# A change to a kernel

A Trainium2 kernel in raw Bass. Each change is traced through the code before it is run; then its result is given, and at the end why.

## The inputs

From the reference program:

~~~python
kernel_name = 'mk_flamingo_gated_d1_seqx_r8_3654a6'
~~~

The reference program's inputs, by name, type and shape:

~~~text
x: float32 [8, 128, 256]
ctx_2048: float32 [8, 128, 256]
g_xattn: float32 [1]
g_ffn: float32 [1]
L0_xattn_w: float32 [256]
L0_xattn_u: float32 [256]
L0_ffn_SU_ug: float32 [256]
L0_ffn_SU_dp: float32 [1024]
L0_ffn_Wscale_ug: float32 [2048]
L0_ffn_Wscale_dp: float32 [256]
L0_ffn_W_up: float32 [1024, 256]
L0_ffn_W_gate: float32 [1024, 256]
L0_ffn_W_down: float32 [256, 1024]
~~~

## The kernel

This version passes the check below. Parts that the changes do not touch are left out, as marked.

~~~python
from contextlib import ExitStack
import concourse.bass as bass
from concourse import mybir
F32 = mybir.dt.float32
F32R = mybir.dt.float32r
ALU = mybir.AluOpType
ACT = mybir.ActivationFunctionType
P = 128
NB = 8
C = 256
INTER = 1024
CT = C // P
JT = INTER // P
GB = 2
NG = NB // GB
GT = GB * P
GROUPS = ((0,), (1,), (2,), (3,))
LAST = len(GROUPS) - 1
SLOTS = len(GROUPS) * JT
EPS = 1e-5
C_MAX, C_MIN = 56.0, -50.0
M_NEG, M_POS = 0.45, 0.05
SCALE_DP = INTER ** -0.5
V_W, V_U, V_SUG, V_SDP, V_SUP, V_SGATE, V_WDP = 0, 2, 4, 6, 14, 22, 30
NV = 32
NBANKS = 4
LAG = 5
WHOLE = (0,)
HELD = (0, 1)
RING = 4
NM = JT // 2
# ... lines 32 to 38 stand in the diff
    3: [("m", 3)],
    4: [("fwht", 1)],
    5: [("ones", 1)],
    6: [("spread", 1)],
    12: [("fwht", 2)],
    13: [("ones", 2)],
    14: [("spread", 2)],
    19: [("fwht", 3)],
    20: [("ones", 3)],
# ... lines 48 to 55 stand in the diff
    2: [("m_hi", 2), ("x_hi", 1)],
    3: [("w_hi", 7), ("m_hi", 3), ("square", 1)],
    6: [("f_hi", 1)],
    7: [("exp_block", (("recip", 2),))],
    11: [("x_hi", 2), ("square", 2)],
    14: [("f_hi", 2), ("exp_block", (("recip", 3),))],
    18: [("x_hi", 3), ("square", 3)],
# ... lines 63 to 69 stand in the diff
    0: [("mix_num", 1), ("m_lo", 1), ("estimate", 1)],
    1: [("newton", 1)],
    2: [("x1", 1), ("w_lo", 4), ("m_lo", 2), ("x_lo", 1), ("w_lo", 6), ("scan_a", 2)],
    4: [("var", 1), ("m_lo", 3), ("f_copy", 1)],
    6: [("f_scaled", 1), ("f_lo", 1), ("mix_den", 2), ("av", 2), ("scan_av", 2), ("mix_num", 2)],
# ... lines 75 to 79 left out
    14: [("scan_av", 3), ("error", 3), ("mix_num", 3)],
    16: [("estimate", 3), ("newton", 3)],
    17: [("x1", 3)],
    18: [("x_lo", 3)],
    20: [("f_copy", 3)],
    21: [("var", 3)],
# ... lines 86 to 92 stand in the diff
    8: [("sum", 2)],
    10: [("rstd2", 2)],
    15: [("sum", 3)],
    19: [("rstd2", 3)],
# ... lines 97 to 103 left out
def width(q):
    return GT * len(GROUPS[group(q)])
# ... lines 106 to 121 left out
def build(nc, x, xt, ct, rows, consts, gates, steps, weights, w_down, out):
    with ExitStack() as stack:
        def sb(name, shape, dt=F32):
            return stack.enter_context(nc.sbuf_tensor(name, shape, dt))
        def bank(name):
            return stack.enter_context(nc.psum_tensor(name, [P, 512], F32))
        def sem(name):
            return stack.enter_context(nc.semaphore(name))
        X = sb("X", [P, NB, C])
        XT = sb("XT", [P, NG, CT, GT])
        V = sb("V", [P, NG, CT, GB, P])
        VR = sb("VR", [CT, P])
        CV = sb("CV", [P, 3 * P + NV])
        GATES = sb("GATES", [P, 2])
        STEP = sb("STEP", [32 + CT, CT, GT])
        STEPR = sb("STEPR", [P, CT, GT], F32R)
# ... lines 138 to 144 stand in the diff
        GG = sb("GG", [P, CT, CT, P], F32R)
        AT = sb("AT", [P, CT, CT, P], F32R)
        D0 = sb("D0", [P, CT, GB, P])
        ALPHA = sb("ALPHA", [P, JT])
        WN = sb("WN", [P, 2, JT, C])
        WTH = sb("WTH", [P, 2, JT, CT, P], F32R)
        WTL = sb("WTL", [P, 2, JT, CT, P], F32R)
# ... lines 152 to 157 left out
        MV1 = sb("MV1", [P, NB, 2])
        VE1, RS1 = (sb(n, [P, NB]) for n in ("VE1", "RS1"))
        EA = sb("EA", [P, NG - len(HELD), CT, GB, P])
        SQ = sb("SQ", [P, CT * GT + 1])
        SP_ = sb("SP_", [P, CT * GT + 1])
        DEN, R0 = (sb(n, [P, 2, CT, GB, P]) for n in ("DEN", "R0"))
# ... lines 164 to 166 left out
        FX_COPY = sb("FXC", [P, CT, GT])
        VE2, RS2 = (sb(n, [P, GB]) for n in ("VE2", "RS2"))
        YS = sb("YS", [P, CT, GB, P])
        AT2 = sb("AT2", [P, CT, CT, P])
        FN = sb("FN", [P, CT, GT])
        FH = sb("FH", [P, NG, CT, GT], F32R)
        FL = sb("FL", [P, NG, CT, GT], F32R)
        S = sb("S", [P, RING * GT])
# ... lines 175 to 178 left out
        OD = bank("OD")
        KZ = bank("KZ")
        FX = bank("FX")
        VB = bank("VB")
        HAD, IDENT, HN, VT = CV[:, 0:P], CV[:, P:2 * P], CV[:, 2 * P:3 * P], CV[:, 3 * P:3 * P + NV]
        x_in = [sem(f"x{i}_in") for i in range(3)]
        xt_in = [sem(f"xt{i}_in") for i in range(3)]
        ctx_in = [sem(f"ctx{i}_in") for i in range(3)]
        const_in, gate_in, row_in, step_in, stored = (sem(n) for n in ("const_in", "gate_in", "row_in", "step_in", "stored"))
        down_in = [sem(f"down{h}_in") for h in range(2)]
        w_in = {(m, h): sem(f"w{m}{h}_in") for m in range(2) for h in range(2)}
        step_clear, plus_clear, pads, d_clear, half, ones_set = (sem(n) for n in (
            "step_clear", "plus_clear", "pads", "d_clear", "half", "ones_set"))
        tanh_gate, decay_low, decay_exp, c_ready, m_ready, ratio_ready, decay_set, alpha, outs = (sem(n) for n in (
            "tanh_gate", "decay_low", "decay_exp", "c_ready", "m_ready", "ratio_ready", "decay_set", "alpha", "outs"))
        signs, wplus, steps_r, centers, at_ready = (sem(n) for n in (
            "signs", "wplus", "steps_r", "centers", "at_ready"))
        filled, m_full, m_hi, m_left, w_full, w_hi, w_left, ni_ready = (sem(n) for n in (
            "filled", "m_full", "m_hi", "m_left", "w_full", "w_hi", "w_left", "ni_ready"))
        by_dve, by_pool, by_act = ({n: sem(f"{n}_{e}") for n in SHARED} for e in ("dve", "pool", "act"))
        stats1, mv1, ve1, rstd1, k_turned, a_ready = (sem(n) for n in ("stats1", "mv1", "ve1", "rstd1", "k_turned", "a_ready"))
        scanned_a, scanned_v, den_ready, av_ready, num_ready = (sem(n) for n in ("scanned_a", "scanned_v", "den_ready", "av_ready", "num_ready"))
# ... lines 201 to 207 stand in the diff
            return min(g, 2)
        def total(g, t):
            if g == LAST:
                return (OD, KZ)[(g + t) % 2][:, 0:GT * len(GROUPS[g])]
            return (OD, KZ)[g % 2][:, t * GT:(t + 1) * GT]
# ... lines 213 to 221 left out
        def gate_part(q):
            return fill(("up", q))[:, 0:GT] if width(q) == GT else fill(("gate", q))[:, :]
        def up_part(q):
            return fill(("up", q))[:, GT:2 * GT] if width(q) == GT else fill(("up", q))[:, :]
        def wait_bank_free(eng, item):
            n = INDEX[item] - NBANKS
            if n >= 0:
                kind, k = FILLS[n]
                if kind == "up":
                    eng.wait_ge(h_ready, k + 1)
                elif kind == "gate":
                    eng.wait_ge(silu_ready, k + 1)
                else:
                    wait_shared(eng, kind + "_lo", k)
        def wait_shared(eng, name, *items):
            for on, done in ((ON_DVE, by_dve), (ON_POOL, by_pool), (ON_ACT, by_act)):
                counts = [on[name].index(n) + 1 for n in items if n in on[name]]
                if counts:
                    eng.wait_ge(done[name], max(counts))
        def w_part(tile, n):
            m, j = n % 2, 2 * (n // 2)
            return tile[:, m, j:j + 2, :, :].rearrange("p j t q -> p (j t q)")
        def n_part(n):
            return WN[:, n % 2, 2 * (n // 2):2 * (n // 2) + 2, :].rearrange("p j c -> p (j c)")
        def m_part(tile, a):
            return tile[:, 2 * a:2 * a + 2, :].rearrange("p j c -> p (j c)")
        def exps(g):
            if g in HELD:
                return OD[:, :].rearrange("p (t b q) -> p t b q", t=CT, b=GB)
# ... lines 251 to 260 stand in the diff
            return tile.rearrange("p t b q -> p (t b) q")
        def normalise(eng, g, done):
            eng.wait_ge(rstd1, g + 1)
            for b in range(GB):
                n = GB * g + b
                i = eng.tensor_scalar(X[:, n, :], X[:, n, :], MV1[:, n, 0:1], RS1[:, n:n + 1], ALU.subtract, ALU.mult)
# ... lines 267 to 276 stand in the diff
            eng.tensor_tensor(lanes(DEN[:, g % 2, :, :, :]), lanes(DEN[:, g % 2, :, :, :]), lanes(R0[:, g % 2, :, :, :]), ALU.mult).then_inc(done, 1)
        def split_weight(eng, n, done):
            eng.wait_ge(w_hi, W_HI.index(n) + 1)
            src = fill(("w", n))[:, :] if n in W_FULL else n_part(n)
            eng.tensor_tensor(w_part(WTL, n), src, w_part(WTH, n).bitcast(F32), ALU.subtract).then_inc(done, 1)
        def split_x1(eng, g, done):
            eng.wait_ge(x_hi, X_HI.index(g) + 1)
            if X_HI.index(g):
                eng.wait_ge(f_full, g)
            eng.tensor_tensor(XL[:, :, :], XT[:, g, :, :], XH[:, :, :].bitcast(F32), ALU.subtract).then_inc(done, 1)
        def fly(eng, n, done):
            level, h, sign = n // 4, n // 2 % 2, n % 2
            half = slice(h * JT // 2, (h + 1) * JT // 2)
            if level == 2:
                wait_shared(eng, "fly", 4 + sign, 6 + sign, 4 + 2 * h, 5 + 2 * h)
                eng.tensor_tensor(m_part(DB, n - 8), m_part(DN, sign), m_part(DN, 2 + sign), ALU.subtract if h else ALU.add).then_inc(done, 1)
            elif level:
                wait_shared(eng, "fly", 2 * h, 2 * h + 1)
                s, d = (a[:, half, :].rearrange("p (two r) c -> p two (r c)", two=2) for a in (DB, DN))
                eng.tensor_tensor(d[:, sign, :], s[:, 0, :], s[:, 1, :], ALU.subtract if sign else ALU.add).then_inc(done, 1)
            else:
                eng.wait_ge(down_in[h], 16)
                s, d = (a[:, half, :].rearrange("p (i two) c -> p i two c", two=2) for a in (DN, DB))
                eng.tensor_tensor(d[:, :, sign, :], s[:, :, 0, :], s[:, :, 1, :], ALU.subtract if sign else ALU.add).then_inc(done, 1)
        def rest_of_h(eng, q, done):
            n = width(q)
            eng.wait_ge(h_hi, q + 1)
            eng.tensor_tensor(HL[:, q % JT, 0:n], ring(H, q), HH[:, q % JT, 0:n].bitcast(F32), ALU.subtract).then_inc(done, 1)
        def wait_rest_of_h(eng, q):
            if q in LATE:
                eng.wait_ge(h_lo_late, LATE.index(q) + 1)
            else:
                eng.wait_ge(h_lo, q + 1)
        block = stack.enter_context(nc.Block())
        @block.sync
        def _(sp):
            def load_x(i):
                b = slice(GB * i, GB * (i + 1) if i < 2 else NB)
                sp.dma_start(X[:, b, :], x[:, b, :]).then_inc(x_in[i], 16)
            def load_xt(i):
                g = slice(i, i + 1 if i < 2 else NG)
                sp.dma_start(XT[:, g, :, :], xt[:, g, :, :]).then_inc(xt_in[i], 16)
            def load_ctx(i):
                g = slice(i, i + 1 if i < 2 else NG)
                sp.dma_start(V[:, g, :, :, :], ct[:, g, :, :, :]).then_inc(ctx_in[i], 16)
            def load_w(m, h):
                j = slice(h * JT // 2, (h + 1) * JT // 2)
                sp.dma_start(WN[:, m, j, :], weights[:, m, j, :]).then_inc(w_in[m, h], 16)
            def load_down(h):
                j = slice(h * JT // 2, (h + 1) * JT // 2)
# ... lines 327 to 333 stand in the diff
            load_w(0, 0)
            load_xt(0)
            load_w(1, 0)
            load_down(1)
# ... lines 338 to 344 left out
            for g in range(LAST):
                sp.wait_ge(out_ready, CT * (g + 1))
                sp.dma_start(out[:, g, :, :], XT[:, g, :, :]).then_inc(stored, 16)
            for t in range(CT):
                sp.wait_ge(out_ready, CT * LAST + t + 1)
                sp.dma_start(out[:, GROUPS[LAST][0]:NG, t, :], XT[:, GROUPS[LAST][0]:NG, t, :]).then_inc(stored, 16)
            sp.wait_ge(stored, 16 * (LAST + CT))
        @block.gpsimd
        def _(pool):
            pool.memset(NHALF[:, :], -0.5).then_inc(half, 1)
            pool.memset(STEPR[:, :, :].bitcast(F32), 0.0).then_inc(step_clear, 1)
            pool.memset(WPLUS[:, :].bitcast(F32), 0.0).then_inc(plus_clear, 1)
            pool.memset(D0[:, :, :, 1:P], 1.0).then_inc(d_clear, 1)
            pool.memset(D0[:, :, :, 0:1], 0.0).then_inc(d_clear, 1)
            pool.memset(SQ[:, 0:1], 0.0).then_inc(pads, 1)
            pool.memset(SP_[:, 0:1], 0.0).then_inc(pads, 1)
            pool.memset(MEAN[:, :].bitcast(F32), 1.0 / C).then_inc(ones_set, 1)
# ... lines 362 to 370 stand in the diff
                elif name == "steps":
# ... lines 372 to 382 stand in the diff
                    normalise(pool, g, by_pool["norm1"])
                elif name == "w_lo":
                    split_weight(pool, g, by_pool["w_lo"])
                elif name == "av":
                    multiply_values(pool, g, by_pool["av"])
                elif name == "error":
# ... lines 389 to 396 left out
                elif name == "sum":
                    pool.wait_ge(squared, CT + g)
                    pool.tensor_tensor(FSQ[:, 0, :], FSQ[:, 0, :], FSQ[:, 1, :], ALU.add).then_inc(summed, 1)
# ... lines 400 to 402 left out
                        rest_of_h(pool, q, h_lo)
                for name, g in POOL_STAGES.get(q, []):
                    stage(name, g)
        @block.scalar
# ... lines 407 to 422 stand in the diff
                    act.wait_ge(const_in, 16)
                    for o in range(CT):
                        for t in range(CT):
# ... lines 426 to 441 stand in the diff
                        wait_shared(act, "error", g - 2)
                    act.activation(R0[:, g % 2, :, :, :], DEN[:, g % 2, :, :, :], ACT.Ln).then_inc(ln_ready, 1)
                    act.wait_ge(ln_ready, g + 1)
                    act.activation(R0[:, g % 2, :, :, :], R0[:, g % 2, :, :, :], ACT.Exp, scale=-1.0).then_inc(r0_ready, 1)
                elif name == "exp_block":
                    act.preload_act_table_set("natural_log_exp_and_others")
# ... lines 448 to 450 left out
                elif name == "w_hi":
# ... lines 452 to 457 left out
                    act.activation(w_part(WTH, g), src, ACT.Copy).then_inc(w_hi, 1)
                elif name == "w_lo":
                    act.wait_ge(w_left, W_REST.index(g) + 1)
                    act.activation(w_part(WTL, g), fill(("w", g))[:, :], ACT.Copy).then_inc(by_act["w_lo"], 1)
                elif name == "m_hi":
                    act.wait_ge(m_full, M_FULL.index(g) + 1)
                    act.activation(m_part(MH, g), fill(("m", g))[:, :], ACT.Copy).then_inc(m_hi, 1)
                elif name == "m_lo":
                    act.wait_ge(m_left, M_REST.index(g) + 1)
                    act.activation(m_part(ML, g), fill(("m", g))[:, :], ACT.Copy).then_inc(by_act["m_lo"], 1)
                elif name == "x_hi":
                    act.wait_ge(x1_ready, g + 1)
# ... lines 470 to 486 left out
                elif name == "f_hi":
                    for t in range(CT):
                        act.wait_ge(f_scaled, CT * g + t + 1)
                        act.activation(FH[:, g, t, :], FN[:, t, :], ACT.Copy).then_inc(f_hi, 1)
            def hi(q):
                n = width(q)
                act.wait_ge(h_ready, q + 1)
                act.activation(HH[:, q % JT, 0:n], ring(H, q), ACT.Copy).then_inc(h_hi, 1)
            def gate(q):
# ... lines 496 to 500 left out
                act.wait_ge(filled, FILLED["up" if width(q) == GT else "gate", q])
                act.activation(ring(S, q), gate_part(q), ACT.Silu, scale=VT[:, V_SGATE + j:V_SGATE + j + 1]).then_inc(silu_ready, 1)
# ... lines 503 to 511 left out
        def _(dve):
            def setup_rows():
                dve.wait_ge(row_in, 16)
                dve.tensor_scalar(NEGW[:, :], VR[:, :], 0.0, -1.0, ALU.max, ALU.mult).then_inc(wplus, 1)
                dve.wait_ge(wplus, 1)
                dve.wait_ge(plus_clear, 1)
                dve.tensor_copy(WPLUS[0:CT, :], NEGW[:, :]).then_inc(wplus, 1)
                dve.wait_ge(const_in, 16)
# ... lines 520 to 548 stand in the diff
                    dve.tensor_scalar(OUTS[:, :], VT[:, V_WDP:V_WDP + CT], TG[:, 1:2], None, ALU.mult).then_inc(outs, 1)
                elif name == "center":
                    dve.wait_ge(centers, 1)
                    for o in range(CT):
                        dve.tensor_tensor(AT[:, o, :, :], GG[:, o, :, :].bitcast(F32),
                                          FX[:, o * P:(o + 1) * P].unsqueeze(1).broadcast_to([P, CT, P]), ALU.subtract).then_inc(at_ready, 1)
                elif name == "stats1":
                    dve.wait_ge(x_in[arrival(g)], 16)
                    for n in range(GB * g, GB * (g + 1)):
                        dve.bn_stats(BS1[:, n, :], X[:, n, :]).then_inc(stats1, 1)
                    dve.wait_ge(stats1, (g + 1) * GB)
# ... lines 560 to 565 stand in the diff
                    multiply_values(dve, g, by_dve["av"])
                elif name == "scan_a":
                    dve.wait_ge(decay_set, CT)
# ... lines 569 to 575 stand in the diff
                    dve.wait_ge(pads, 2)
# ... lines 577 to 595 stand in the diff
                                                     in1=states(SP_)[:, t, :, :], op0=ALU.mult, op1=ALU.add)
                    i.then_inc(num_ready, 1)
                elif name == "error":
                    reciprocal_error(dve, g, by_dve["error"])
                elif name == "estimate":
                    dve.wait_ge(r0_ready, g + 1)
                    dve.wait_ge(num_ready, g + 1)
                    dve.tensor_tensor(lanes(values(g)), lanes(values(g)), lanes(R0[:, g % 2, :, :, :]), ALU.mult).then_inc(y0_ready, 1)
# ... lines 604 to 613 stand in the diff
                        dve.wait_ge(f_full, 1)
                    xg = XT[:, g, :, :].rearrange("p t (b q) -> p (t b) q", q=P)
                    dve.scalar_tensor_tensor(out=xg, in0=lanes(mixed(g)), scalar=TG[:, 0:1], in1=xg, op0=ALU.mult, op1=ALU.add).then_inc(x1_ready, 1)
                elif name == "x_lo":
                    split_x1(dve, g, by_dve["x_lo"])
                elif name == "f_copy":
                    dve.wait_ge(squared, CT + g)
                    if g:
                        dve.wait_ge(f_scaled, CT * g)
                    dve.tensor_copy(FX_COPY[:, :, :], FX[:, :].rearrange("p (t n) -> p t n", t=CT)).then_inc(f_copied, 1)
                elif name == "var":
                    dve.wait_ge(v_full, g + 1)
                    if g:
                        dve.wait_ge(rstd2, g)
                    dve.tensor_scalar(VE2[:, :], VB[:, 0:GB], EPS * C, None, ALU.add).then_inc(v_eps, 1)
# ... lines 629 to 641 stand in the diff
                elif name == "w_lo":
                    split_weight(dve, g, by_dve["w_lo"])
                elif name == "m_lo":
                    dve.wait_ge(m_hi, M_HI.index(g) + 1)
                    dve.tensor_tensor(m_part(ML, g), fill(("m", g))[:, :], m_part(MH, g).bitcast(F32), ALU.subtract).then_inc(by_dve["m_lo"], 1)
            def out_of(g, t):
                xg = XT[:, GROUPS[g][0]:GROUPS[g][-1] + 1, t, :]
                dve.wait_ge(down_full, g + 1 if g < LAST else LAST + 1 + t)
                dve.scalar_tensor_tensor(out=xg, in0=total(g, t).rearrange("p (g n) -> p g n", n=GT), scalar=OUTS[:, t:t + 1], in1=xg,
                                         op0=ALU.mult, op1=ALU.add).then_inc(out_ready, 1)
            def hidden(q):
                j, n = q % JT, width(q)
                dve.wait_ge(silu_ready, q + 1)
                if n > GT:
                    dve.wait_ge(filled, FILLED["up", q])
                if q == 0:
                    dve.wait_ge(alpha, 1)
# ... lines 659 to 661 left out
                dve.scalar_tensor_tensor(out=ring(H, q), in0=ring(S, q), scalar=ALPHA[:, j:j + 1], in1=up_part(q),
                                         op0=ALU.mult, op1=ALU.mult).then_inc(h_ready, 1)
# ... lines 664 to 676 left out
        def _(pe):
            def stage(name, g):
                if name == "keys":
# ... lines 680 to 701 stand in the diff
                    for t in range(CT):
                        i = pe.matmul(FX[:, 0:CT * P].rearrange("p (o q) -> p o q", o=CT), MEAN[:, :], GG[:, :, t, :], start=(t == 0), stop=(t == CT - 1))
                    i.then_inc(centers, 1)
                elif name == "m":
                    item = ("m", g)
                    wait_bank_free(pe, item)
                    pe.wait_ge(const_in, 16)
                    if g in SUMMED:
                        wait_shared(pe, "fly", 8 + g)
                        a = pe.matmul(fill(item)[:, :], HAD, m_part(DB, g), start=True, stop=False, skip_group_check=True)
                    else:
                        wait_shared(pe, "fly", *(4 + 2 * i + g % 2 for i in range(2)))
# ... lines 714 to 718 left out
                elif name == "m_rest":
                    pe.wait_ge(m_hi, M_HI.index(g) + 1)
                    pe.wait_ge(ni_ready, 1)
                    pe.matmul(fill(("m", g))[:, :], NI[:, :], m_part(MH, g), start=False, stop=True, skip_group_check=True).then_inc(m_left, 1)
                elif name == "w":
                    item, m, j = ("w", g), g % 2, 2 * (g // 2)
                    wait_bank_free(pe, item)
                    pe.wait_ge(const_in, 16)
# ... lines 727 to 731 left out
                elif name == "w_rest":
                    pe.wait_ge(w_hi, W_HI.index(g) + 1)
                    pe.wait_ge(ni_ready, 1)
                    pe.matmul(fill(("w", g))[:, :], NI[:, :], w_part(WTH, g), start=False, stop=True, skip_group_check=True).then_inc(w_left, 1)
                elif name == "fwht_x":
                    pe.wait_ge(at_ready, CT)
                    pe.wait_ge(xt_in[0], 16)
                    for t in range(CT):
                        for o in range(CT):
                            pe.matmul(FX[:, o * GT:(o + 1) * GT], AT[:, o, t, :].bitcast(F32), XT[:, g, t, :],
                                      start=(o == t == 0), stop=False, skip_group_check=True)
                elif name == "fwht":
                    if g:
                        pe.wait_ge(f_copied, g)
# ... lines 746 to 753 stand in the diff
                    elif g in WHOLE:
                        pe.wait_ge(x1_ready, g + 1)
                        for t in range(CT):
                            for o in range(CT):
                                i = pe.matmul(FX[:, o * GT:(o + 1) * GT], AT[:, o, t, :].bitcast(F32), XT[:, g, t, :],
                                              start=(o == t == 0), stop=(t == CT - 1), skip_group_check=True)
# ... lines 760 to 769 left out
                elif name == "ones":
                    pe.wait_ge(ones_set, 2)
                    if g:
                        pe.wait_ge(f_scaled, CT * g)
# ... lines 774 to 776 left out
                    else:
                        for t in range(CT):
                            pe.wait_ge(squared, t + 1)
                            for b in range(GB):
                                i = pe.matmul(VB[:, b:b + 1], FSQ[:, t, b * P:(b + 1) * P], ONES[:, 0:1], start=(t == b == 0), stop=(t == CT - 1),
                                              skip_group_check=True)
                    i.then_inc(v_full, 1)
                elif name == "spread":
                    pe.wait_ge(rstd2, g + 1)
                    for b in range(GB):
# ... lines 787 to 836 stand in the diff
                for k, (m, h) in enumerate(((MH, HH), (ML, HH), (MH, HL))):
                    a = pe.matmul(total(g, t), m[:, j, t * P:(t + 1) * P], h[:, j, 0:n],
                                  start=(j == 0 and k == 0 and (t == 0 or g == LAST)), stop=(j == JT - 1 and k == 2), skip_group_check=True)
                if j == JT - 1 and (t == CT - 1 or g == LAST):
                    a.then_inc(down_full, 1)
            def down(q):
                g, j = divmod(q, JT)
                wait_rest_of_h(pe, q)
                if q < JT and j % 2 == 0:
                    wait_shared(pe, "m_lo", j // 2)
                for t in range(CT):
                    if j == 0 and (t == 0 or g == LAST):
                        user = g - 2 + t
# ... lines 850 to 856 stand in the diff
            for q in range(-1, SLOTS):
                if q >= 0:
                    up(q)
# ... lines 860 to 877 left out
def kernel(**inputs):
# ... lines 879 to 886 left out
    steps = np.kron(np.eye(CT, dtype=np.float32), np.tile(np.arange(P, dtype=np.float32), GB))
# ... lines 888 to 908 left out
~~~

## The check

Each version is built for the chip and then run in the instruction-level simulator with its race detector on. The run must end, and the outputs must be finite and agree with the reference within bounds. A version can fail by a data race, a semaphore race, a deadlock, NaN or inf, wrong values, a read of memory that it has not written, or a refusal by the build. The simulator fills memory that was never written with NaN and refuses most reads of bytes that still belong to an earlier tile. The race detector takes semaphore waits and drains, with what follows from them, as order. Queue order serves between TensorE's matmuls and transposes, except in the row-tile case below; on another engine it does not order a compute instruction's write after an earlier compute instruction's read, whatever the distance. It also counts as data races, when nothing orders them, two engines on one PSUM bank and 32-partition quadrant, reads included; two matmuls from different row tiles of one tiling mode into one bank and quadrant; and two Pool instructions in which different Q7 cores both read or both write the same 16 partitions, the cores being counted from each operand's start partition. A wait on an engine's compute instruction covers its earlier compute instructions. Most reads of SBUF or PSUM bytes last written under another tensor's name are refused, padding included.

## Change 1, to the kernel above

~~~diff
--- before.py
+++ after.py
@@ -32,7 +32,7 @@
 SUMMED = (2,3)
 LATE = (SLOTS - 1,)
 PE_STAGES = {
-    -1: [("warm", 18), ("keys", 0), ("center", 0), ("w", 0), ("keys", 1), ("w_rest", 0), ("w", 1), ("w", 2), ("fwht_x", 0),
+    -1: [("keys", 0), ("center", 0), ("w", 0), ("keys", 1), ("w_rest", 0), ("w", 1), ("w", 2), ("fwht_x", 0),
         ("w_rest", 1), ("fwht", 0), ("w", 3), ("ones", 0), ("w_rest", 2), ("m", 0), ("spread", 0), ("w_rest", 3), ("keys", 2)],
     0: [("keys", 3), ("m", 1)],
     2: [("m", 2)],
@@ -48,8 +48,8 @@
     22: [("spread", 3)],
 }
 ACT_STAGES = {
-    -1: [("setup", 0), ("decay", 0), ("keys", 0), ("signs", 0), ("recip", 0), ("w_hi", 0), ("w_hi", 1), ("gated", 0), ("w_lo", 0),
-        ("keys", 1), ("square", 0), ("w_hi", 2), ("w_hi", 3), ("w_hi", 4), ("w_lo", 1), ("recip", 1), ("f_hi", 0), ("keys", 2),
+    -1: [("setup", 0), ("tanh", 0), ("signs", 0), ("decay", 0), ("ratio", 0), ("keys", 0), ("recip", 0), ("w_hi", 0), ("w_hi", 1), ("gated", 0), ("w_lo", 0),
+        ("keys", 1), ("square", 0), ("w_hi", 2), ("w_hi", 3), ("w_hi", 4), ("w_lo", 1), ("recip", 1), ("keys", 2),
         ("w_lo", 2), ("w_hi", 5), ("w_lo", 3), ("m_hi", 0), ("keys", 3)],
     0: [("m_hi", 1)],
     1: [("w_hi", 6)],
@@ -63,7 +63,7 @@
     22: [("f_hi", 3)],
 }
 DVE_STAGES = {
-    -1: [("stats1", 0), ("setup_rows", 0), ("norm1", 0), ("setup_shift", 0), ("stats1", 1), ("scan_a", 0), ("mix_den", 0), ("norm1", 1),
+    -1: [("stats1", 0), ("setup_rows", 0), ("norm1", 0), ("alpha", 0), ("stats1", 1), ("scan_a", 0), ("mix_den", 0), ("norm1", 1),
         ("av", 0), ("scan_av", 0), ("center", 0), ("mix_num", 0), ("estimate", 0), ("newton", 0), ("stats1", 2), ("stats1", 3),
         ("scan_a", 1), ("outs", 0), ("var", 0), ("mix_den", 1), ("f_copy", 0), ("norm1", 2), ("f_scaled", 0), ("norm1", 3), ("f_lo", 0),
         ("fly", 5), ("fly", 7), ("x1", 0), ("av", 1), ("m_lo", 0), ("scan_av", 1)],
@@ -86,7 +86,7 @@
     22: [("f_scaled", 3), ("f_lo", 3)],
 }
 POOL_STAGES = {
-    -1: [("rstd1", 0), ("steps", 0), ("decay", 0), ("rstd1", 1), ("fly", 0), ("error", 0), ("fly", 1), ("fly", 3), ("fly", 2),
+    -1: [("steps", 0), ("rstd1", 0), ("setup_shift", 0), ("rstd1", 1), ("fly", 0), ("error", 0), ("fly", 1), ("fly", 3), ("fly", 2),
         ("fly", 6), ("fly", 4), ("rstd1", 2), ("rstd2", 0), ("rstd1", 3), ("fly", 10), ("fly", 11), ("error", 1), ("w_lo", 5)],
     1: [("sum", 1), ("w_lo", 7), ("rstd2", 1)],
     4: [("error", 2)],
@@ -138,7 +138,8 @@
         NEGW = sb("NEGW", [CT, P])
         WPLUS = sb("WPLUS", [P, P], F32R)
         TG = sb("TG", [P, 2])
-        DEC, DECAY, SUMU, CUR, RATIO, MPOS, NEGM, OUTS = (sb(n, [P, CT]) for n in ("DEC", "DECAY", "SUMU", "CUR", "RATIO", "MPOS", "NEGM", "OUTS"))
+        DEC, DECAY, SUMU, CUR, RATIO, MPOS, MNEG, NEGM, OUTS = (
+            sb(n, [P, CT]) for n in ("DEC", "DECAY", "SUMU", "CUR", "RATIO", "MPOS", "MNEG", "NEGM", "OUTS"))
         NHALF = sb("NHALF", [P, GB])
         ONES = sb("ONES", [P, P])
         MEAN = sb("MEAN", [P, P], F32R)
@@ -201,7 +202,7 @@
         ln_ready, r0_ready, y0_ready, y_ready = (sem(n) for n in ("ln_ready", "r0_ready", "y0_ready", "y_ready"))
         x1_ready, x_hi, f_full, squared, summed, v_full, v_eps, rstd2, spread, at2_ready = (sem(n) for n in (
             "x1_ready", "x_hi", "f_full", "squared", "summed", "v_full", "v_eps", "rstd2", "spread", "at2_ready"))
-        f_copied, f_scaled, f_hi, f_lo = (sem(n) for n in ("f_copied", "f_scaled", "f_hi", "f_lo"))
+        f_copied, f_scaled, f_first, f_hi, f_lo = (sem(n) for n in ("f_copied", "f_scaled", "f_first", "f_hi", "f_lo"))
         silu_ready, h_ready, h_hi, h_lo, h_lo_late, down_full, out_ready = (sem(n) for n in (
             "silu_ready", "h_ready", "h_hi", "h_lo", "h_lo_late", "down_full", "out_ready"))
         def arrival(g):
@@ -251,10 +252,14 @@
             return EA[:, g - len(HELD), :, :, :]
         def values(g):
             if g in HELD:
-                return OD[:, :].rearrange("p (t b q) -> p t b q", t=CT, b=GB)
+                return (OD if g else VB)[:, :].rearrange("p (t b q) -> p t b q", t=CT, b=GB)
             return V[:, g, :, :, :]
+        def keys(g, t):
+            return (VB if g == 0 and t else KZ)[:, t * GT:(t + 1) * GT]
         def mixed(g):
             return YS[:, :, :, :] if g == 0 else values(g)
+        def scans(tile, g):
+            return 2 * (g + 1) + (CT - 1 if tile is SQ else 0)
         def states(tile):
             return tile[:, 0:CT * GT].rearrange("p (t b q) -> p t b q", t=CT, b=GB)
         def lanes(tile):
@@ -267,10 +272,9 @@
             i.then_inc(done, 1)
         def multiply_values(eng, g, done):
             eng.wait_ge(ctx_in[arrival(g)], 16)
-            if g in HELD:
+            eng.wait_ge(a_ready, CT * (g + 1))
+            if g in HELD and g:
                 eng.wait_ge(den_ready, g + 1)
-            else:
-                eng.wait_ge(a_ready, g + 1)
             eng.tensor_tensor(lanes(values(g)), lanes(exps(g)), lanes(V[:, g, :, :, :]), ALU.mult).then_inc(done, 1)
         def reciprocal_error(eng, g, done):
             eng.wait_ge(r0_ready, g + 1)
@@ -327,7 +331,6 @@
                 sp.dma_start(DN[:, j, :], w_down[:, j, :]).then_inc(down_in[h], 16)
             load_x(0)
             sp.dma_start(VR[:, :], rows).then_inc(row_in, 16)
-            sp.dma_start(STEP[:, :, :].rearrange("p t n -> p (t n)"), steps).then_inc(step_in, 16)
             load_x(1)
             load_ctx(0)
             load_down(0)
@@ -362,9 +365,7 @@
             pool.memset(ONES[:, :], 1.0 / C).then_inc(ones_set, 1)
             def stage(name, g):
                 if name == "rstd1":
-                    pool.wait_ge(mv1, g + 1)
                     part = slice(GB * g, GB * (g + 1))
-                    pool.tensor_scalar(VE1[:, part], MV1[:, part, 1], EPS, None, ALU.add).then_inc(ve1, 1)
                     pool.wait_ge(half, 1)
                     pool.wait_ge(ve1, g + 1)
                     pool.tensor_tensor(RS1[:, part], VE1[:, part], NHALF[:, :], ALU.pow).then_inc(rstd1, 1)
@@ -372,11 +373,18 @@
                     pool.wait_ge(step_clear, 1)
                     pool.wait_ge(step_in, 16)
                     pool.tensor_copy(STEPR[0:32 + CT, :, :], STEP[:, :, :]).then_inc(steps_r, 1)
-                elif name == "decay":
-                    pool.wait_ge(d_clear, 2)
-                    pool.wait_ge(decay_exp, 1)
-                    for t in range(CT):
-                        pool.tensor_scalar(D0[:, t, :, 1:P], D0[:, t, :, 1:P], DECAY[:, t:t + 1], None, ALU.mult).then_inc(decay_set, 1)
+                elif name == "setup_shift":
+                    pool.wait_ge(const_in, 16)
+                    pool.tensor_scalar(SUMU[:, :], VT[:, V_W:V_W + CT], 0.0, None, ALU.max).then_inc(c_ready, 1)
+                    pool.wait_ge(c_ready, 1)
+                    pool.tensor_tensor(SUMU[:, :], SUMU[:, :], VT[:, V_U:V_U + CT], ALU.add).then_inc(c_ready, 1)
+                    pool.wait_ge(c_ready, 2)
+                    pool.tensor_scalar(CUR[:, :], SUMU[:, :], C_MAX, C_MIN, ALU.min, ALU.max).then_inc(c_ready, 1)
+                    pool.wait_ge(c_ready, 3)
+                    pool.tensor_scalar(MPOS[:, :], CUR[:, :], 0.0, -M_POS, ALU.max, ALU.mult).then_inc(m_ready, 1)
+                    pool.tensor_scalar(MNEG[:, :], CUR[:, :], -M_NEG, None, ALU.mult).then_inc(m_ready, 1)
+                    pool.wait_ge(m_ready, 2)
+                    pool.tensor_tensor(NEGM[:, :], MNEG[:, :], MPOS[:, :], ALU.add).then_inc(m_ready, 1)
                 elif name == "fly":
                     fly(pool, g, by_pool["fly"])
                 elif name == "norm1":
@@ -407,16 +415,22 @@
         def _(act):
             def stage(name, g):
                 if name == "setup":
+                    act.dma_start(CV[:, :], consts).then_inc(const_in, 16)
+                    act.dma_start(STEP[:, :, :].rearrange("p t n -> p (t n)"), steps).then_inc(step_in, 16)
                     act.dma_start(GATES[:, :], gates).then_inc(gate_in, 16)
-                    act.dma_start(CV[:, :], consts).then_inc(const_in, 16)
                     act.preload_act_table_set("exp_and_others")
+                elif name == "tanh":
                     act.wait_ge(gate_in, 16)
                     act.activation(TG[:, 0:1], GATES[:, 0:1], ACT.Tanh, scale=-1.0).then_inc(tanh_gate, 1)
                     act.activation(TG[:, 1:2], GATES[:, 1:2], ACT.Tanh).then_inc(tanh_gate, 1)
-                    act.preload_act_table_set("natural_log_exp_and_others")
                 elif name == "decay":
                     act.wait_ge(decay_low, 1)
                     act.activation(DECAY[:, :], DEC[:, :], ACT.Exp).then_inc(decay_exp, 1)
+                    act.wait_ge(d_clear, 2)
+                    act.wait_ge(decay_exp, 1)
+                    for t in range(CT):
+                        act.activation(D0[:, t, :, 1:P], D0[:, t, :, 1:P], ACT.Copy, scale=DECAY[:, t:t + 1]).then_inc(decay_set, 1)
+                elif name == "ratio":
                     act.wait_ge(c_ready, 3)
                     act.activation(RATIO[:, :], CUR[:, :], ACT.Exp).then_inc(ratio_ready, 1)
                 elif name == "signs":
@@ -426,16 +440,18 @@
                             act.activation(GG[:, o, t, :], HN if o and t else HAD, ACT.Copy, scale=VT[:, V_SUG + t:V_SUG + t + 1]).then_inc(signs, 1)
                     act.activation(NI[:, :], IDENT, ACT.Copy, scale=-1.0).then_inc(ni_ready, 1)
                 elif name == "keys":
-                    act.wait_ge(k_turned, g + 1)
+                    if g == 1:
+                        act.wait_ge(den_ready, 1)
+                        wait_shared(act, "av", 0)
+                    for t in range(CT):
+                        act.wait_ge(k_turned, g + CT if g else t + 1)
+                        if g == t == 0:
+                            act.wait_ge(m_ready, 3)
+                        act.activation(exps(g)[:, t, :, :], keys(g, t).rearrange("p (b q) -> p b q", b=GB),
+                                       ACT.Exp, bias=NEGM[:, t:t + 1]).then_inc(a_ready, 1)
+                elif name == "recip":
                     if g == 0:
-                        act.wait_ge(m_ready, 2)
-                    elif g in HELD:
-                        act.wait_ge(y_ready if g == 1 else x1_ready, g)
-                    for t in range(CT):
-                        i = act.activation(exps(g)[:, t, :, :], KZ[:, t * GT:(t + 1) * GT].rearrange("p (b q) -> p b q", b=GB),
-                                           ACT.Exp, bias=NEGM[:, t:t + 1])
-                    i.then_inc(a_ready, 1)
-                elif name == "recip":
+                        act.preload_act_table_set("natural_log_exp_and_others")
                     act.wait_ge(den_ready, g + 1)
                     if g > 1:
                         act.wait_ge(y0_ready, g - 1)
@@ -520,29 +536,23 @@
                 dve.tensor_scalar(DEC[:, :], VT[:, V_W:V_W + CT], 0.0, None, ALU.min).then_inc(decay_low, 1)
                 dve.wait_ge(wplus, 2)
                 dve.tensor_tensor(WPLUS[32:32 + CT, :], NEGW[:, :], WPLUS[0:CT, :].bitcast(F32), ALU.subtract).then_inc(wplus, 1)
-            def setup_shift():
-                dve.wait_ge(const_in, 16)
-                dve.tensor_scalar(SUMU[:, :], VT[:, V_W:V_W + CT], 0.0, None, ALU.max).then_inc(c_ready, 1)
-                dve.wait_ge(c_ready, 1)
-                dve.tensor_tensor(SUMU[:, :], SUMU[:, :], VT[:, V_U:V_U + CT], ALU.add).then_inc(c_ready, 1)
-                dve.wait_ge(c_ready, 2)
-                dve.tensor_scalar(CUR[:, :], SUMU[:, :], C_MAX, C_MIN, ALU.min, ALU.max).then_inc(c_ready, 1)
-                dve.wait_ge(c_ready, 3)
-                dve.tensor_scalar(MPOS[:, :], CUR[:, :], 0.0, -M_POS, ALU.max, ALU.mult).then_inc(m_ready, 1)
-                dve.wait_ge(m_ready, 1)
-                dve.scalar_tensor_tensor(out=NEGM[:, :], in0=CUR[:, :], scalar=-M_NEG, in1=MPOS[:, :], op0=ALU.mult, op1=ALU.add).then_inc(m_ready, 1)
-                dve.scalar_tensor_tensor(out=ALPHA[:, :], in0=VT[:, V_SUP:V_SUP + JT], scalar=SCALE_DP, in1=VT[:, V_SDP:V_SDP + JT],
-                                         op0=ALU.mult, op1=ALU.mult).then_inc(alpha, 1)
             def scan(tile, g, steps, done):
-                dve.tensor_tensor_scan(tile[:, 1:CT * GT + 1], D0[:, :, :, :].rearrange("p t b q -> p (t b q)"), steps,
-                                       0.0, ALU.mult, ALU.add).then_inc(done, 1)
-                dve.wait_ge(done, 2 * g + 1)
+                n = 1 if g or tile is SP_ else CT
+                for t in range(n):
+                    if n > 1:
+                        dve.wait_ge(a_ready, t + 1)
+                    part = slice(t * CT * GT // n, (t + 1) * CT * GT // n)
+                    dve.tensor_tensor_scan(tile[:, part.start + 1:part.stop + 1], D0[:, :, :, :].rearrange("p t b q -> p (t b q)")[:, part],
+                                           steps[:, part], 0.0, ALU.mult, ALU.add).then_inc(done, 1)
+                dve.wait_ge(done, scans(tile, g) - 1)
                 dve.memset(tile[:, P:CT * GT:P], 0.0).then_inc(done, 1)
             def stage(name, g):
                 if name == "setup_rows":
                     setup_rows()
-                elif name == "setup_shift":
-                    setup_shift()
+                elif name == "alpha":
+                    dve.wait_ge(const_in, 16)
+                    dve.scalar_tensor_tensor(out=ALPHA[:, :], in0=VT[:, V_SUP:V_SUP + JT], scalar=SCALE_DP, in1=VT[:, V_SDP:V_SDP + JT],
+                                             op0=ALU.mult, op1=ALU.mult).then_inc(alpha, 1)
                 elif name == "outs":
                     dve.wait_ge(const_in, 16)
                     dve.wait_ge(tanh_gate, 2)
@@ -560,6 +570,9 @@
                     for n in range(GB * g, GB * (g + 1)):
                         i = dve.bn_aggr(MV1[:, n, :], BS1[:, n, :])
                     i.then_inc(mv1, 1)
+                    dve.wait_ge(mv1, g + 1)
+                    part = slice(GB * g, GB * (g + 1))
+                    dve.tensor_scalar(VE1[:, part], MV1[:, part, 1], EPS, None, ALU.add).then_inc(ve1, 1)
                 elif name == "norm1":
                     normalise(dve, g, by_dve["norm1"])
                 elif name == "av":
@@ -569,7 +582,8 @@
                     dve.wait_ge(pads, 2)
                     if g:
                         dve.wait_ge(den_ready, g)
-                    dve.wait_ge(a_ready, g + 1)
+                    if g:
+                        dve.wait_ge(a_ready, CT * (g + 1))
                     scan(SQ, g, OD[:, :] if g in HELD else exps(g).rearrange("p t b q -> p (t b q)"), scanned_a)
                 elif name == "scan_av":
                     dve.wait_ge(decay_set, CT)
@@ -577,19 +591,19 @@
                     if g:
                         dve.wait_ge(num_ready, g)
                     wait_shared(dve, "av", g)
-                    scan(SP_, g, OD[:, :] if g in HELD else values(g).rearrange("p t b q -> p (t b q)"), scanned_v)
+                    scan(SP_, g, values(g).rearrange("p t b q -> p (t b q)"), scanned_v)
                 elif name == "mix_den":
                     if g == 0:
                         dve.wait_ge(ratio_ready, 1)
                     elif g > 1:
-                        dve.wait_ge(y_ready, g - 1)
-                    dve.wait_ge(scanned_a, 2 * (g + 1))
+                        dve.wait_ge(y_ready, g - 2 + CT)
+                    dve.wait_ge(scanned_a, scans(SQ, g))
                     for t in range(CT):
                         i = dve.scalar_tensor_tensor(out=DEN[:, g % 2, t, :, :], in0=exps(g)[:, t, :, :], scalar=RATIO[:, t:t + 1],
                                                      in1=states(SQ)[:, t, :, :], op0=ALU.mult, op1=ALU.add)
                     i.then_inc(den_ready, 1)
                 elif name == "mix_num":
-                    dve.wait_ge(scanned_v, 2 * (g + 1))
+                    dve.wait_ge(scanned_v, scans(SP_, g))
                     num = values(g)
                     for t in range(CT):
                         i = dve.scalar_tensor_tensor(out=num[:, t, :, :], in0=num[:, t, :, :], scalar=RATIO[:, t:t + 1],
@@ -604,10 +618,15 @@
                 elif name == "newton":
                     wait_shared(dve, "error", g)
                     dve.wait_ge(y0_ready, g + 1)
-                    dve.scalar_tensor_tensor(out=lanes(mixed(g)), in0=lanes(DEN[:, g % 2, :, :, :]), scalar=2.0, in1=lanes(values(g)),
-                                             op0=ALU.subtract, op1=ALU.mult).then_inc(y_ready, 1)
+                    if g == 0:
+                        for t in range(CT):
+                            dve.scalar_tensor_tensor(out=mixed(g)[:, t, :, :], in0=DEN[:, g, t, :, :], scalar=2.0, in1=values(g)[:, t, :, :],
+                                                     op0=ALU.subtract, op1=ALU.mult).then_inc(y_ready, 1)
+                    else:
+                        dve.scalar_tensor_tensor(out=lanes(mixed(g)), in0=lanes(DEN[:, g % 2, :, :, :]), scalar=2.0, in1=lanes(values(g)),
+                                                 op0=ALU.subtract, op1=ALU.mult).then_inc(y_ready, 1)
                 elif name == "x1":
-                    dve.wait_ge(y_ready, g + 1)
+                    dve.wait_ge(y_ready, g + CT)
                     dve.wait_ge(tanh_gate, 1)
                     dve.wait_ge(xt_in[arrival(g)], 16)
                     if g == 0:
@@ -629,13 +648,21 @@
                 elif name == "f_scaled":
                     dve.wait_ge(f_copied, g + 1)
                     dve.wait_ge(spread, g + 1)
-                    if g:
-                        dve.wait_ge(f_hi, CT * g)
+                    if g > 1:
+                        dve.wait_ge(f_hi, CT * (g - 1))
+                    if g:
                         dve.wait_ge(f_lo, g)
+                    if g == 0:
+                        for t in range(CT):
+                            dve.tensor_tensor(FH[:, g, t, :], FX_COPY[:, t, :], VB[:, GT:2 * GT], ALU.mult).then_inc(f_first, 1)
                     for t in range(CT):
                         dve.tensor_tensor(FN[:, t, :], FX_COPY[:, t, :], VB[:, GT:2 * GT], ALU.mult).then_inc(f_scaled, 1)
                 elif name == "f_lo":
-                    dve.wait_ge(f_hi, CT * (g + 1))
+                    if g:
+                        dve.wait_ge(f_hi, CT * g)
+                    else:
+                        dve.wait_ge(f_first, CT)
+                        dve.wait_ge(f_scaled, CT)
                     dve.tensor_tensor(FL[:, g, :, :], FN[:, :, :], FH[:, g, :, :].bitcast(F32), ALU.subtract).then_inc(f_lo, 1)
                 elif name == "fly":
                     fly(dve, g, by_dve["fly"])
@@ -680,22 +707,18 @@
                     if g == 0:
                         pe.wait_ge(const_in, 16)
                     else:
-                        pe.wait_ge(a_ready, g)
+                        pe.wait_ge(a_ready, CT * g)
                     wait_shared(pe, "norm1", g)
                     for t in range(CT):
                         for b in range(GB):
-                            pe.matmul(KZ[:, t * GT + b * P:t * GT + (b + 1) * P], X[:, GB * g + b, t * P:(t + 1) * P], IDENT, is_transpose=True,
-                                      start=(t == 0 and b == 0), stop=False, skip_group_check=True)
-                    if g == 0:
-                        pe.wait_ge(wplus, 3)
-                        pe.wait_ge(steps_r, 1)
-                    for t in range(CT):
-                        i = pe.matmul(KZ[:, t * GT:(t + 1) * GT], WPLUS[:, :], STEPR[:, t, :], start=False, stop=True, skip_group_check=True)
-                    i.then_inc(k_turned, 1)
-                elif name == "warm":
-                    pe.wait_ge(ones_set, 1)
-                    for n in range(g):
-                        pe.matmul(VB[:, 0:P], MEAN[:, :], MEAN[:, :], start=True, stop=True, skip_group_check=True)
+                            pe.matmul(keys(g, t)[:, b * P:(b + 1) * P], X[:, GB * g + b, t * P:(t + 1) * P], IDENT, is_transpose=True,
+                                      start=(b == 0 and (t == 0 or g == 0)), stop=False, skip_group_check=True)
+                        if g == t == 0:
+                            pe.wait_ge(wplus, 3)
+                            pe.wait_ge(steps_r, 1)
+                        i = pe.matmul(keys(g, t), WPLUS[:, :], STEPR[:, t, :], start=False, stop=True, skip_group_check=True)
+                        if g == 0 or t:
+                            i.then_inc(k_turned, 1)
                 elif name == "center":
                     pe.wait_ge(signs, CT * CT)
                     pe.wait_ge(ones_set, 1)
@@ -746,8 +769,8 @@
                         pe.wait_ge(squared, CT + g - 1)
                     if g == 0:
                         pe.wait_ge(at2_ready, 1)
-                        pe.wait_ge(y_ready, 1)
                         for t in range(CT):
+                            pe.wait_ge(y_ready, t + 1)
                             for o in range(CT):
                                 i = pe.matmul(FX[:, o * GT:(o + 1) * GT], AT2[:, o, t, :], YS[:, t, :, :].rearrange("p b q -> p (b q)"),
                                               start=False, stop=(t == CT - 1), skip_group_check=True)
@@ -787,50 +810,47 @@
                         i = pe.matmul(VB[:, GT + b * P:GT + (b + 1) * P], RS2[:, b:b + 1].broadcast_to([P, P]), IDENT, is_transpose=True,
                                       start=(b == 0), stop=(b == GB - 1), skip_group_check=True)
                     i.then_inc(spread, 1)
-            def up(q):
+            def product(q, m, w, f, t, start, stop):
                 g, j = divmod(q, JT)
-                n = width(q)
-                chunks = slice(GROUPS[g][0], GROUPS[g][-1] + 1)
-                if n == GT:
-                    wait_bank_free(pe, ("up", q))
-                else:
-                    wait_bank_free(pe, ("gate", q))
+                dst = gate_part(q) if m == 0 else up_part(q)
+                return pe.matmul(dst, w[:, m, j, t, :], f[:, g, t, :], start=start, stop=stop, skip_group_check=True)
+            def up_head(q):
+                g, j = divmod(q, JT)
+                wait_bank_free(pe, ("up", q))
                 fresh = g == 0 and j % 2 == 0
                 if fresh:
                     pe.wait_ge(w_hi, max(W_HI.index(j), W_HI.index(j + 1)) + 1)
-                def product(m, w, f, t, start, stop):
-                    dst = gate_part(q) if m == 0 else up_part(q)
-                    return pe.matmul(dst.rearrange("p (g n) -> p g n", n=GT), w[:, m, j, t, :], f[:, chunks, t, :],
-                                     start=start, stop=stop, skip_group_check=True)
-                if n == GT:
-                    for t in range(CT):
-                        if j == 0:
-                            pe.wait_ge(f_hi, CT * GROUPS[g][-1] + t + 1)
-                        for m in range(2):
-                            product(m, WTH, FH, t, t == m == 0, False)
-                    if fresh:
-                        wait_shared(pe, "w_lo", j, j + 1)
+                for t in range(CT):
+                    if j == 0:
+                        if g:
+                            pe.wait_ge(f_hi, CT * (g - 1) + t + 1)
+                        else:
+                            pe.wait_ge(f_first, t + 1)
                     for m in range(2):
-                        for t in range(CT):
-                            product(m, WTL, FH, t, False, False)
-                    if j == 0:
-                        pe.wait_ge(f_lo, GROUPS[g][-1] + 1)
-                    for m in range(2):
-                        for t in range(CT):
-                            a = product(m, WTH, FL, t, False, t == CT - 1)
-                    a.then_inc(filled, 1)
+                        product(q, m, WTH, FH, t, t == m == 0, False)
+                if fresh:
+                    wait_shared(pe, "w_lo", j, j + 1)
+                for m in range(2):
+                    for t in range(CT):
+                        product(q, m, WTL, FH, t, False, False)
+            def up_tail(q):
+                g, j = divmod(q, JT)
+                if j == 0:
+                    pe.wait_ge(f_lo, g + 1)
+                for m in range(2):
+                    for t in range(CT):
+                        a = product(q, m, WTH, FL, t, False, t == CT - 1)
+                a.then_inc(filled, 1)
+            def up(q):
+                if q == 0:
+                    up_head(0)
+                    up_head(1)
+                    up_tail(0)
+                elif q == 1:
+                    up_tail(1)
                 else:
-                    for m in range(2):
-                        if m:
-                            wait_bank_free(pe, ("up", q))
-                        if j == 0 and m == 0:
-                            pe.wait_ge(f_hi, CT * (GROUPS[g][-1] + 1))
-                        for w, f in ((WTH, FH), (WTL, FH), (WTH, FL)):
-                            if j == 0 and m == 0 and f is FL:
-                                pe.wait_ge(f_lo, GROUPS[g][-1] + 1)
-                            for t in range(CT):
-                                a = product(m, w, f, t, w is WTH and f is FH and t == 0, f is FL and t == CT - 1)
-                        a.then_inc(filled, 1)
+                    up_head(q)
+                    up_tail(q)
             def down_part(q, t):
                 g, j = divmod(q, JT)
                 n = width(q)
@@ -850,7 +870,7 @@
                         if user >= 0:
                             pe.wait_ge(out_ready, CT * (user + 1))
                         elif user == -1:
-                            pe.wait_ge(a_ready, NG)
+                            pe.wait_ge(a_ready, CT * NG)
                         else:
                             pe.wait_ge(x1_ready, len(HELD))
                     down_part(q, t)
~~~

### Trace

1. The hunks in order:
 - PE stages drop `("warm", 18)`.
 - ACT stages split out `tanh` and `ratio`, and drop `("f_hi", 0)`.
 - DVE stages put `alpha` where `setup_shift` was. Pool gains `setup_shift` and loses `decay`.
 - New tile MNEG, [P, CT]. New semaphore `f_first`.
 - `values(0)` moves from OD to VB. `keys(0, 1)` lies in VB[:, 256:512]. `scans` is a count helper.
 - `multiply_values` gets new waits.
 - The STEP load moves from SP to the ACT queue.
 - The VE1 add moves from Pool to DVE.
 - The D0 scaling moves from Pool to ACT.
 - ACT `keys` increments `a_ready` per t.
 - `scan` splits SQ for g=0 into two halves.
 - `y_ready`, `k_turned` and `a_ready` thresholds change.
 - `newton` 0 is split. `f_scaled` writes FH for g=0.
 - PE `keys` goes per t. `up` splits into `up_head` and `up_tail`.

2. Setup chain. Does Pool `setup_shift` feed everything? It increments `c_ready` to 3 and `m_ready` to 3. ACT `ratio` waits `c_ready` 3 and `keys` waits `m_ready` 3. MNEG is written before NEGM reads it, behind `pool.wait_ge(m_ready, 2)`. All operands are SBUF. ACT's `decay` waits `d_clear` 2 and `decay_exp` 1, then scales D0 by DECAY from SBUF. STEP is loaded with `step_in` 16 before Pool's `steps` copy. VE1 is written on DVE behind `mv1` g+1, and Pool still waits `ve1` g+1. This closes.

3. `k_turned`. Group 0 increments twice (t=0, t=1), later groups once at t=1. ACT waits 1 and 2 for g=0, then g+CT: 3, 4, 5 for g=1, 2, 3. The counts agree. Within g=0, PE writes t=0 into KZ and t=1 into VB, so ACT reading KZ after `k_turned` 1 does not share a bank with PE writing VB. Both banks get a start flag on b=0 (`t == 0 or g == 0`). For g=1 the start comes once, at t=0, in KZ, and the WPLUS product follows the transposes of its own columns. An fp32 transpose sets the written bits, as the Trainium skill's PSUM page has it, so the product adds. The next group's keys wait `a_ready` CT*g, i.e. 2, 4, 6. These close.

4. `values(0)` in VB. `av` 0 waits `a_ready` 2, which follows ACT's read of VB. It reads OD and V (one PSUM input) and writes VB. `scan_av`, `mix_num`, `estimate` and `newton` are on DVE with semaphores between them. PE's `ones` 0 writes VB only behind `squared`, which follows `fwht` 0 and its `y_ready` waits 1 and 2, so `newton` has finished reading VB. ACT `keys` 1 overwrites OD after `den_ready` 1 and `av` 0, and that covers the readers of `exps(0)`. This closes.

5. `scan` counts. For SQ, `scans(SQ, g)` = 2(g+1)+1. At g=0, the two scans take `scanned_a` to 2, the wait is for 2 and the memset makes 3. At g=1, the scan gives 4, the wait is 4, the memset gives 5. At g=3 it ends at 9. For SP_ the values are 2(g+1): 2, 4, 6, 8. The second half starts with initial 0.0, while D0's first element per block is 0, so nothing carries over. The values close.

6. Does the first half of that scan run while ACT still writes the same bank? `exps(0)` is in HELD, so it is `OD[:, :]`, one 2 KiB bank of [P, 512] fp32. ACT runs
 `for t in range(CT): act.wait_ge(k_turned, ...)` and `act.activation(exps(g)[:, t, :, :], ...).then_inc(a_ready, 1)`.
 At t=0 it writes OD columns 0 to 255, taking `a_ready` to 1. At t=1 it waits only `k_turned` 2 and writes OD columns 256 to 511.
 DVE `scan_a` 0 waits `decay_set` 2, `pads` 2, and now skips `a_ready` 2 because of `if g:`. Inside `scan`, n = 2, and at t=0 the wait is `dve.wait_ge(a_ready, t + 1)` = 1. It then scans `steps[:, 0:256]`, which is OD columns 0 to 255 on all 128 partitions.

7. Is there another order between those two? `decay_set` comes from ACT's earlier `decay` stage, so it says nothing about `keys` t=1. The `k_turned` 2 increment comes from PE, whose waits inside `keys` 0 are `const_in`, `norm1` 0, `wplus` 3 and `steps_r` 1, all before the scan. ACT has no wait on `scanned_a` before its t=1 write. Nothing puts the DVE read before the ACT write, and the `a_ready` 2 wait comes only after the t=0 scan is issued. The columns are disjoint, but the bank and all four quadrants are shared. The Trainium skill's PSUM page gives ScalarE and VectorE in one bank and quadrant as a collision even at disjoint columns. The check counts it as a data race. The separation of the input into KZ and VB does nothing for the shared output bank. The suspicion stands.

8. `y_ready`. Group 0 gives 2, then one each: 3, 4, 5. `x1` waits g+2: 2 to 5. `mix_den` waits g-2+2 = 2 for g=2 and 3 for g=3, the last readers of DEN[:, g % 2]. The counts agree.

9. FH and FL. `f_first` reaches 2, and `up_head(0)` waits 1 then 2. `f_lo` 0 waits `f_first` 2 and `f_scaled` 2. `f_hi` now starts at g=1, so `f_lo` g waits 2g and `f_scaled` g>1 waits 2(g-1). `up_head` for g=1 waits 1 and 2. FH is declared F32R and DVE writes it as such, in SBUF. This closes.

10. `up(0)` issues the heads of q=0 and q=1 before tail 0. The `filled` increments still come in order, 0 then 1. The FILLS order is left out, so which item holds up 1's bank before it cannot be checked. The waits seen for the items of PE's -1 list (`w_lo` 0 to 3, `m_lo` 0) come from ACT and DVE stages already in the -1 lists. No cycle shows.

11. Weighing. The sums, counts and stage orders agree, and no deadlock shows. The one break is in OD: ACT's second exponential write against DVE's first half scan, unordered on every schedule and in the same bank and quadrants. It comes very early, before any output could be compared. The forecast is a data race reported there.

Verdict before the run: it fails with a data race (chance of passing: 5 in 100).

### Result

The version failed with a data race.

~~~text
PsumBankConflict: PSUM bank conflict (core 0): DVE READ(OD) and the earlier Activation WRITE(OD) both use PSUM bank 4, partitions 0-31, and nothing orders them: the earlier instruction is Activation instruction #16 and engine DVE is only synchronized with Activation instructions through #15.
Prior Instruction I-250 : ACT Activation wait:S[k_turned]>=2 out=[dt.float32@OD_set+256:[[512, 128], [1, 256]]] in=[dt.float32@VB_set+256:[[512, 128], [1, 256]], dt.float32@NEGM_set+1:[[2, 128], [1, 1]], 1, 0] func=ActivationFunctionType.Exp  update:S[a_ready]++1
Current Instruction I-549 : DVE TensorScalarPtr wait:S[a_ready]>=1 out=[dt.float32@SQ_set+1:[[513, 128], [1, 256]]] in=[dt.float32@D0_set:[[512, 128], [1, 256]], 0, dt.float32@OD_set:[[512, 128], [1, 256]]] op0=AluOpType.mult reverse0=False op1=AluOpType.add reverse1=False apply_transpose=False is_tensor_scalar_addr=False is_scalar_tensor_tensor=True is_tensor_tensor_scan=True negate_second_output=False  update:S[scanned_a]++1
~~~

## Trying a fix

Steps 6 and 7 already found this. In the message, `a_ready` >= 1 belongs to DVE I-549, scanning OD columns 0 to 255; ACT I-250, behind `k_turned` >= 2, writes from OD+256. ACT #16 against a DVE synchronized through #15 is that missing second increment. The first scan must wait for `a_ready` CT.

~~~diff
--- before.py
+++ after.py
@@ -541,5 +541,5 @@
                 for t in range(n):
                     if n > 1:
-                        dve.wait_ge(a_ready, t + 1)
+                        dve.wait_ge(a_ready, CT)
                     part = slice(t * CT * GT // n, (t + 1) * CT * GT // n)
                     dve.tensor_tensor_scan(tile[:, part.start + 1:part.stop + 1], D0[:, :, :, :].rearrange("p t b q -> p (t b q)")[:, part],
~~~

Both half scans now follow both exponential writes, and ACT's next write of OD already waits `den_ready` 1 and `av` 0. Neither exponential waits on the scan, so no cycle arises, and `scanned_a` still counts 2, then 3. The split keys, banks and scan remain. The remaining risk is a later fault hidden by this early stop, likely around `up_head(1)` and the left-out FILLS order. Chance of passing: 83 in 100.

The patched version passed the check.

The pass confirms that DVE waiting for `a_ready` CT cures the fault, and that no other fault stopped this version; it was not run on a chip. Some order between the first half scan and ACT's second exponential is needed while both halves lie in OD; the patch puts the scan last. It gives up the first half scan's overlap with ACT's second exponential: both passes of the loop now wait for the same count, so the split `scan` remains in form only. The forecast's remaining risk was a guess at the left-out FILLS order, and the pass shows no such fault. The printed lines show no second place to mend.

## Why change 1 failed

The deciding rule, two engines in one bank and 32-partition quadrant, reads included, comes from the check and the Trainium skill's PSUM page. Before the change, `i.then_inc(a_ready, 1)` followed ACT's last write and DVE waited for it, so both writes had ended before the scan read. On a chip the error, and mostly wrong data in the read, are to be expected whenever the two accesses overlap in time; that was not run.

The trace in hindsight. The verdict was right. Steps 6 and 7 decided it: they found the wait on `a_ready` 1 against ACT's second write to OD, and ruled out `k_turned` and `decay_set` as order. Step 5's counts recompute: `scans(SQ, 0)` is 3, the waits are 2 and then 4, and the last count is 9. Step 8's `y_ready` waits, 2 to 5 for `x1` and 2 and 3 for `mix_den`, also hold. Step 10 could not check the left-out FILLS order and partly guessed that no cycle arises. The failing run does not settle that; the patched version, with the same `up` code, ended without a deadlock.

To carry over. When a change splits one semaphore increment into one per half so that a reader on another engine starts early, check whether both halves lie in one PSUM bank and quadrant. If they do, the accesses of the two engines must be ordered one way or the other: disjoint columns do not separate two engines there, reads included.
